# A change to a kernel

A Trainium2 kernel in raw Bass. Each change is traced through the code before it is run; then its result is given, and at the end why.

## The inputs

From the reference program:

~~~python
kernel_name = 'mk_conv_preact_d2_conv_nchw512_r4_75d9f8'
~~~

The reference program's inputs, by name, type and shape:

~~~text
x: float32 [32, 128, 28, 28]
L0_conv_weight: float32 [128, 128, 3, 3]
L0_conv_bias: float32 [128]
L0_conv_mask_weight: float32 [128]
L0_conv_filter: float32 [128, 1]
L1_conv_ln_w: float32 [128]
L1_conv_ln_b: float32 [128]
L1_conv_q_w: float32 [128, 128]
L1_conv_k_w: float32 [128, 128]
L1_conv_v_w: float32 [128, 128]
L1_conv_o_w: float32 [128, 128]
L1_conv_W1: float32 [8, 16, 16]
L1_conv_b1: float32 [8, 1, 16]
L1_conv_ttt_ln_w: float32 [8, 16]
L1_conv_ttt_ln_b: float32 [8, 16]
L1_conv_lr_w: float32 [8, 1, 128]
L1_conv_lr_b: float32 [8, 1, 1]
L1_conv_tok_idx_delta: float32 [16]
L1_conv_post_w: float32 [128]
L1_conv_post_b: float32 [128]
~~~

## The kernel

This version passes the check below. Parts that the changes do not touch are left out, as marked.

~~~python
from contextlib import ExitStack
import numpy as np
import concourse.bass as bass
from concourse import mybir
ALU = mybir.AluOpType
ACT = mybir.ActivationFunctionType
AX = mybir.AxisListType
F32 = mybir.dt.float32
F16 = mybir.dt.float16
B, C, H, W = 32, 128, 28, 28
HW = H * W
PH, PW = H + 2, W + 2
GN_CH = 4
NH, HD, CS = 8, 16, 16
GB = 8
NG = B // GB
NCH = HW // CS
GP = 2
NS = NCH * GP
SC = GP * C
ROWS = 14
HALF = ROWS * W
RING = 24
FRONT = B - GB
CONV_SCALE = 256.0
W_SCALE = 256.0
STATE_SCALE = 16.0
ROUND = 12582912.0
PROJ = 3 * C + NH
# ... lines 30 to 37 left out
        self.sem, self.names = sem, names.split()
    def count(self, name, turn):
        return turn * len(self.names) + self.names.index(name) + 1
class Step:
    def __init__(self, sem):
        self.sem = sem
    def count(self, turn):
        return turn + 1
# ... lines 46 to 48 left out
    def sem(self, turn):
        return self.sems[turn % len(self.sems)]
    def count(self, turn):
        return (turn // len(self.sems) + 1) * self.each
class Carver:
    def __init__(self, raw):
        self.raw, self.at = raw, 0
# ... lines 56 to 69 left out
def program(nc, x, convw, vecs, wqkvl, wo, rows, w1b1, gmat, ramp, ident, causal, blk, invtok, rope, out):
    ctx = ExitStack()
    with ctx:
        def sb(name, shape, dt=F32):
            return ctx.enter_context(nc.sbuf_tensor(name, shape, dt))
        def sem(name):
            return ctx.enter_context(nc.semaphore(name))
        def steps(name, names):
            return Steps(sem(name), names)
        def step(name):
            return Step(sem(name + "_done"))
# ... lines 81 to 86 left out
        vec = sb("vec", [C, NVEC])
        row = sb("row", [128, NROW])
        rope_s = sb("rope_s", [128, 2, NCH, HD])
        ident_s = sb("ident_s", [128, 128])
        wo_s = sb("wo_s", [C, C])
        wo_p = sb("wo_p", [C, C])
        out_bias = sb("out_bias", [C, 1])
        bias = sb("bias", [128, PROJ])
        g2 = sb("g2", [128, C])
        blk16 = sb("blk16", [128, 128], F16)
        fold16 = sb("fold16", [128, CS], F16)
        tok = sb("tok", [128, CS])
        cmask = sb("cmask", [128, CS])
        wa16 = sb("wa16", [C, 4 * C], F16)
# ... lines 101 to 106 stand in the diff
        b16 = sb("b16", [128, GP, 2, 2, SC], F16)
        lssq = sb("lssq", [128, 2, GP])
        lstd = sb("lstd", [128, 2, GP])
        lrstd = sb("lrstd", [128, 2, GP])
        lgt = sb("lgt", [128, 3, 2, GP, NH])
        gate = sb("gate", [128, 3, 2, GP, NH])
        zs = sb("zs", [128, 4, GP * NH])
        m12 = sb("m12", [128, 2, GP * NH])
# ... lines 115 to 121 stand in the diff
        xres = late[:, 0:RING * HW].rearrange("c (b n) -> c b n", n=HW)
        second = Carver(late)
        mbd = second.cut([NG, NH, GB, CS, 2], F16)
        ktqt1 = second.cut([2, NG, NH, GB, CS, 2], F16)
        ktqt0 = second.cut([2, NG, NH, GB, CS, 2], F16)
        ktqt = [ktqt0, ktqt1]
        third = 4 * NH * GB * 2 * HD
        kq_sets = [kqk[:, 0:2 * third].rearrange("p (s b e) -> p s b e", b=GB, e=2 * HD),
                   kqk[:, third:3 * third].rearrange("p (s b e) -> p s b e", b=GB, e=2 * HD)]
        blocks = kqk[:, :].rearrange("p (o g h b d a) -> p o g h b d a", o=3, g=NG, h=NH, b=GB, a=2)
# ... lines 132 to 142 left out
        mean_m = tables.cut([128])
# ... lines 144 to 178 left out
        kqt16 = scan.cut([2, NG, NH, CS, 2], F16)
# ... lines 180 to 187 left out
        oo = scan.cut([SC])
        on = scan.cut([SC])
# ... lines 190 to 193 left out
        p_x = [bank("p_x0"), bank("p_x1")]
# ... lines 195 to 199 left out
        s_group = [sem(f"x_group_{q}_loaded") for q in range(NG)]
# ... lines 201 to 204 left out
        s_const = sem("constants_set")
        s_mwn = sem("mask_weight_prepared")
        s_prep = sem("tables_prepared")
        s_fold = sem("weights_folded")
        s_folded = sem("folded_weights_split")
        s_kq_zero = sem("kq_blocks_zeroed")
        s_kt_zero = [sem("kt_blocks_0_zeroed"), sem("kt_blocks_1_zeroed")]
        s_m_zero = sem("m_blocks_zeroed")
        s_x2 = [sem(f"x2_group_{q}_stored") for q in range(NG)]
# ... lines 214 to 226 left out
        xs_a = steps("image_scaled", "whole high")
# ... lines 228 to 232 left out
        kt_landed = landed("kt_blocks", 2, GB)
        qt_landed = landed("qt_blocks", 2, GB)
# ... lines 235 to 237 left out
        x_square_done = step("x_square")
        ln_root_done = step("ln_root")
# ... lines 240 to 245 stand in the diff
        rope_sum_done = step("rope_sum")
        qk_high_done = step("qk_high")
# ... lines 248 to 254 left out
        qt_copy_done = step("qt_copy")
# ... lines 256 to 265 left out
        z_rate_done = step("z_rate")
# ... lines 267 to 283 left out
        o_done = step("o")
# ... lines 285 to 290 left out
        o_sum_q_done = step("o_sum_q")
        post_stats_done = step("post_stats")
# ... lines 293 to 308 stand in the diff
            return ap.rearrange("p (h d) -> p h d", d=HD)
        def over_dims(ap):
            n = ap.shape[1]
            return ap.rearrange("p (h o) -> p h o", o=1).to_broadcast([128, n, HD])
        def over_pair(ap):
            return ap.rearrange("p (o c) -> p o c", o=1).to_broadcast([128, GP, C])
        def pair(ap):
            return ap.rearrange("p (g c) -> p g c", g=GP)
        def guard(f):
# ... lines 318 to 323 stand in the diff
                return []
            return [GB * q + k for k in ([i] if i < 4 else [4 + 2 * (i - 4), 5 + 2 * (i - 4)])]
        @block.sync
        def _(sp):
# ... lines 328 to 340 left out
            def x2_store(q):
                sp.wait_ge(ev_v.sem, ev_v.count("half1", GB * q + GB - 1))
                at = (GB * q) % RING
                if q == NG - 1:
                    sp.dma_start(x2_t.rearrange("b c n -> c b n"), xres[:, at:at + GB, :]).then_inc(s_x2[q], 16)
                else:
                    for k in range(GB):
                        sp.dma_start(x2_d[:, :, GB * q + k, :].rearrange("n c t -> c n t"),
                                     xres[:, at + k, :].rearrange("c (n t) -> c n t", t=CS)).then_inc(s_x2[q], 16)
            def xs_store(b):
                sp.wait_ge(xs_p.sem, xs_p.count(b))
                part = xs16[:, b % 2, :, :].rearrange("c n a -> c (n a)")
                if b >= FRONT:
                    sp.dma_start(xs_t[b - FRONT], part).then_inc(s_xs[b % 2], 16)
                else:
                    sp.dma_start(xs_d[:, :, b, :].rearrange("n c e -> c n e"),
                                 part.rearrange("c (n e) -> c n e", e=2 * CS)).then_inc(s_xs[b % 2], 16)
            for b in range(B):
                if b % GB == 0 and b > 0:
                    x2_store(b // GB - 1)
                for i in scaled_at(b):
                    xs_store(i)
                    if i < GB and i % 2 == 1:
                        if i == 1:
                            sp.wait_ge(s_x2[0], 16 * GB)
                        sp.wait_ge(xs_a.sem, xs_a.count("whole", i))
# ... lines 367 to 394 left out
            @guard_chunk
            def kq_spread(c):
# ... lines 397 to 404 left out
                    sp.wait_ge(grad_done.sem, grad_done.count(2 * c - 3))
                part = hl16[:, c % 2, :, :, :, :].rearrange("p o g (h d) a -> p (o g h) (d a)", d=HD)
# ... lines 407 to 418 stand in the diff
                if c < 2:
                    sp.wait_ge(s_kt_zero[c], 1)
# ... lines 421 to 435 stand in the diff
                sp.wait_ge(m_high_done.sem, m_high_done.count(c))
                if c == 0:
                    sp.wait_ge(s_m_zero, 1)
                else:
                    sp.wait_ge(o_done.sem, o_done.count(2 * c - 1))
                part = mc16.rearrange("p (s t) a -> p s (t a)", t=CS)
                whole = mbd.rearrange("p g h b t a -> p (g h) b (t a)")
                for b in range(GB):
                    at = slice(b * CS, (b + 1) * CS)
                    sp.dma_start(whole[at, :, b, :], part[at]).then_inc(m_landed.sem(c), 16)
# ... lines 446 to 452 stand in the diff
                turn(k)
            for k in range(2):
                sp.wait_ge(y_stored.sem(NCH - 1 - k), y_stored.count(NCH - 1 - k))
        @block.gpsimd
        def _(pool):
            pool.memset(pad[:, :, :, :, :], 0.0).then_inc(s_const, 1)
            pool.memset(eps_s[:, 0:1], 1e-5).then_inc(s_const, 1)
# ... lines 460 to 465 stand in the diff
                c = ab[:, b % 2, 1, :].rearrange("p (o j) -> p o j", o=1).to_broadcast([C, H, W])
                pool.tensor_tensor(mk.rearrange("p (i j) -> p i j", j=W), a, c, ALU.add).then_inc(cv_p.sem, 1)
            def relu_low(b):
                pool.wait_ge(cv_s.sem, cv_s.count("high", b))
                pool.tensor_tensor(pad[:, b % 2, 1, 1:H + 1, 1:W + 1], xm[:, b % 2, :].rearrange("p (i j) -> p i j", j=W),
                                   pad[:, b % 2, 0, 1:H + 1, 1:W + 1], ALU.subtract).then_inc(cv_p.sem, 1)
            def scaled_low(b):
                pool.wait_ge(xs_a.sem, xs_a.count("high", b))
                pool.tensor_tensor(xs16[:, b % 2, :, 1], xs32[:, b % 2, :], xs16[:, b % 2, :, 0], ALU.subtract).then_inc(xs_p.sem, 1)
# ... lines 475 to 477 left out
            for b in range(B):
# ... lines 479 to 481 left out
                if b == 7:
                    pool.wait_ge(s_folded, N_FOLDED)
# ... lines 484 to 487 left out
            pool.wait_ge(xs_a.sem, xs_a.count("whole", 3 * GB - 1))
            pool.memset(ktqt0.rearrange("p o g h b t a -> p (o g h b t a)"), 0.0).then_inc(s_kt_zero[0], 1)
# ... lines 490 to 492 left out
            def o_scaled(s):
                pool.wait_ge(o_hat_done.sem, o_hat_done.count(s))
                pool.tensor_tensor(pair(oo), pair(oo), over_pair(row[:, R_G:R_G + C]), ALU.mult).then_inc(o_scaled_done.sem, 1)
            @guard
            def o_sum_q(s):
                pool.wait_ge(o_scaled_done.sem, o_scaled_done.count(s))
                pool.wait_ge(q_out_done.sem, q_out_done.count(s))
                pool.tensor_tensor(oo, oo, qo[:, s % 6, :], ALU.add).then_inc(o_sum_q_done.sem, 1)
            @guard
            def w_low(s):
                c, p = s // 2, s % 2
                pool.wait_ge(w_high_done.sem, w_high_done.count(s))
                pool.tensor_tensor(w16[:, p, (c + 1) % 2, 1, :], wst[:, p, :], w16[:, p, (c + 1) % 2, 0, :],
                                   ALU.subtract).then_inc(w_low_done.sem, 1)
            @guard
            def b_low(s):
                c, p = s // 2, s % 2
                pool.wait_ge(b_high_done.sem, b_high_done.count(s))
                pool.tensor_tensor(b16[:, p, (c + 1) % 2, 1, :], bst[:, p, :], b16[:, p, (c + 1) % 2, 0, :],
                                   ALU.subtract).then_inc(b_low_done.sem, 1)
# ... lines 513 to 519 left out
            def g_hat(s):
                pool.wait_ge(g_scaled_done.sem, g_scaled_done.count(s))
                pool.wait_ge(target_done.sem, target_done.count(s))
                pool.tensor_tensor(gp[:, 0, :], gp[:, 0, :], u[:, s % 4, :], ALU.add).then_inc(g_hat_done.sem, 1)
# ... lines 524 to 526 left out
                pool.tensor_tensor(gp[:, 1, :], gp[:, 0, :], xh, ALU.mult).then_inc(g_dot_done.sem, 1)
            @guard
            def g_both(s):
# ... lines 530 to 535 stand in the diff
                pool.wait_ge(norm_done.sem, norm_done.count(s))
                if s >= 1:
                    pool.wait_ge(rope_sum_done.sem, rope_sum_done.count(s - 1))
                part = heads(nrm[:, 0:2, :].rearrange("p o c -> p (o c)"))
                dst = heads(rb.rearrange("p o c -> p (o c)"))
                for lo, other in ((0, 8), (8, 0)):
                    table = rope_s[:, 1, n, lo:lo + 8].rearrange("p (o d) -> p o d", o=1).to_broadcast([128, 2 * GP * NH, 8])
                    mm = pool.tensor_tensor(dst[:, :, lo:lo + 8], part[:, :, other:other + 8], table, ALU.mult)
                mm.then_inc(rope_sin_done.sem, 1)
            @guard
            def rope_sum(s):
# ... lines 547 to 552 left out
                pool.tensor_tensor(qk.rearrange("p o c -> p (o c)"), ra.rearrange("p o c -> p (o c)"),
                                   rb.rearrange("p o c -> p (o c)"), ALU.add).then_inc(rope_sum_done.sem, 1)
            @guard
            def q_out(s):
# ... lines 557 to 559 left out
                pool.tensor_tensor(pair(qo[:, s % 6, :]), pair(qk[:, 0, :]), over_pair(row[:, R_B:R_B + C]), ALU.add).then_inc(q_out_done.sem, 1)
# ... lines 561 to 567 left out
            def target(s):
                pool.wait_ge(k_scaled_done.sem, k_scaled_done.count(s))
                pool.wait_ge(norm_done.sem, norm_done.count(s))
                pool.tensor_tensor(u[:, s % 4, :], u[:, s % 4, :], nrm[:, 2, :], ALU.subtract).then_inc(target_done.sem, 1)
            def turn(k):
                rope_sin(2 * k)
                o_scaled(2 * k - 6)
                o_sum_q(2 * k - 6)
                g_both(2 * k - 4)
                rope_sum(2 * k)
                k_scaled(2 * k)
                g_scaled(2 * k - 3)
                target(2 * k)
                g_hat(2 * k - 3)
# ... lines 582 to 587 stand in the diff
                o_sum_q(2 * k - 5)
                w_low(2 * k - 4)
# ... lines 590 to 601 left out
        def _(act):
            act.wait_ge(s_const, N_CONST)
            def gn_root(i, first, n):
                act.wait_ge(gn_p.sem, gn_p.count("var", i))
                act.activation(gstd[:, first:first + n], p_gn[:, B:B + n], ACT.Sqrt, bias=eps_s[:, 0:1]).then_inc(gn_s.sem, 1)
            def normalise(b):
                if b >= 4:
                    act.wait_ge(cv_v.sem, cv_v.count("masked", b - 4))
                act.activation(gx[:, b % 4, :], image_of(b), ACT.Identity, bias=gshift[:, b:b + 1],
                               scale=gscale[:, b:b + 1]).then_inc(cv_g.sem, 1)
            def add_bias(b):
                act.wait_ge(cv_g.sem, cv_g.count("gx", b))
                act.activation(image_of(b), image_of(b), ACT.Identity, bias=vec[:, V_BIAS:V_BIAS + 1]).then_inc(cv_g.sem, 1)
            def relu(b):
# ... lines 616 to 620 left out
                act.activation(pad[:, b % 2, 0, 1:H + 1, 1:W + 1], xm[:, b % 2, :].rearrange("p (i j) -> p i j", j=W),
                               ACT.Copy).then_inc(cv_s.sem, 1)
            def scaled(b):
# ... lines 624 to 626 left out
                act.activation(xs32[:, b % 2, :], image_of(b), ACT.Identity, bias=gshift[:, b:b + 1],
                               scale=gscale[:, b:b + 1]).then_inc(xs_a.sem, 1)
                act.wait_ge(xs_a.sem, xs_a.count("whole", b))
# ... lines 630 to 664 left out
            def x_square(s):
# ... lines 666 to 668 left out
                for k in range(GP):
                    last = act.activation(p_j[k][:, 3 * C:4 * C], p_j[k][:, 3 * C:4 * C], ACT.Square, accum_out=lssq[:, s % 2, k:k + 1])
                last.then_inc(x_square_done.sem, 1)
            @guard
            def ln_root(s):
# ... lines 674 to 676 left out
                act.activation(lstd[:, s % 2, :], lssq[:, s % 2, :], ACT.Sqrt, bias=eps_s[:, 3:4],
                               scale=W_SCALE * W_SCALE / C).then_inc(ln_root_done.sem, 1)
            @guard
            def qk_high(s):
# ... lines 681 to 683 left out
                    act.wait_ge(kq_landed.sem(c - 2), kq_landed.count(c - 2))
                for o in range(2):
# ... lines 686 to 698 stand in the diff
                                      p_kt[:, :].rearrange("p (g a n) -> p g a n", g=GP, a=2), ACT.Copy)
            @guard
            def kt_copy(s):
                c = s // 2
                act.wait_ge(fold_k_done.sem, fold_k_done.count(s))
                if c >= 1:
                    act.wait_ge(kt_landed.sem(c - 1), kt_landed.count(c - 1))
                turned_copy(s, 1).then_inc(kt_copy_done.sem, 1)
            @guard
            def qt_copy(s):
                c = s // 2
                act.wait_ge(fold_q_done.sem, fold_q_done.count(s))
                if c >= 1:
                    act.wait_ge(qt_landed.sem(c - 1), qt_landed.count(c - 1))
# ... lines 713 to 718 stand in the diff
                    act.wait_ge(m_landed.sem(c - 1), m_landed.count(c - 1))
                act.activation(mc16[:, :, 0], p_m[:, :], ACT.Copy).then_inc(m_high_done.sem, 1)
            @guard
            def z_square(s):
# ... lines 723 to 725 left out
                act.activation(sq, p_x[s % 2][:, 0:SC], ACT.Square).then_inc(z_square_done.sem, 1)
            @guard
            def z_root(s):
# ... lines 729 to 731 left out
                act.activation(zs[:, 1, :], zs[:, 0, :], ACT.Sqrt, bias=eps_s[:, 2:3], scale=1.0 / HD).then_inc(z_root_done.sem, 1)
            @guard
            def w_high(s):
                c, p = s // 2, s % 2
                act.wait_ge(w_step_done.sem, w_step_done.count(s))
                if s >= 2:
                    act.wait_ge(o_done.sem, o_done.count(s - 2))
                act.activation(w16[:, p, (c + 1) % 2, 0, :], wst[:, p, :], ACT.Copy).then_inc(w_high_done.sem, 1)
            @guard
            def b_high(s):
                c, p = s // 2, s % 2
                act.wait_ge(b_step_done.sem, b_step_done.count(s))
                if s >= 2:
                    act.wait_ge(o_done.sem, o_done.count(s - 2))
                act.activation(b16[:, p, (c + 1) % 2, 0, :], bst[:, p, :], ACT.Copy).then_inc(b_high_done.sem, 1)
            @guard
            def g_high(s):
                act.wait_ge(g_rated_done.sem, g_rated_done.count(s))
                if s >= 2:
                    act.wait_ge(o_done.sem, o_done.count(s - 2))
                    act.wait_ge(grad_done.sem, grad_done.count(s - 2))
                act.activation(g16[:, s % 2, 0, :], gr, ACT.Copy).then_inc(g_high_done.sem, 1)
            @guard
            def o_square(s):
                act.wait_ge(o_done.sem, o_done.count(s))
                if s >= 1:
                    act.wait_ge(o_sum_done.sem, o_sum_done.count(s - 1))
                act.activation(sqo, p_y[:, 0:SC], ACT.Square).then_inc(o_square_done.sem, 1)
            @guard
            def o_root(s):
# ... lines 762 to 764 left out
                act.activation(osm[:, 1, :], osm[:, 0, :], ACT.Sqrt, bias=eps_s[:, 2:3], scale=1.0 / HD).then_inc(o_root_done.sem, 1)
            @guard
            def post_root(s):
                if s >= 1:
                    act.wait_ge(post_inverse_done.sem, post_inverse_done.count(s - 1))
                act.wait_ge(post_aggr_done.sem, post_aggr_done.count(s))
# ... lines 771 to 782 stand in the diff
                act.wait_ge(post_turn_done.sem, post_turn_done.count(s))
                if s >= 1:
                    act.wait_ge(out_project_done.sem, out_project_done.count(s - 1))
                act.activation(ont, p_out[:, 0:SC], ACT.Copy).then_inc(post_copy_done.sem, 1)
            @guard_chunk
            def y_store(c):
                act.wait_ge(final_done.sem, final_done.count(2 * c + 1))
                act.dma_start(out[:, :, CS * c:CS * (c + 1)].rearrange("b c n -> c b n"), xr[:, c % 2, :, :]).then_inc(y_stored.sem(c), 16)
            @guard_chunk
            def xr_load(c):
                if c == 0:
                    for q in range(NG):
                        act.wait_ge(s_x2[q], 16 if q == NG - 1 else 16 * GB)
# ... lines 796 to 799 left out
                act.dma_start(xr[:, c % 2, FRONT:B, :], x2_t[:, :, CS * c:CS * (c + 1)].rearrange("b c n -> c b n")).then_inc(xr_landed.sem(c), 16)
            def turn(k):
# ... lines 802 to 812 left out
                b_high(2 * k - 6)
                qt_copy(2 * k - 4)
# ... lines 815 to 820 stand in the diff
                o_square(2 * k - 6)
                qk_high(2 * k - 1)
# ... lines 823 to 825 left out
                ln_root(2 * k)
                z_square(2 * k - 4)
# ... lines 828 to 834 stand in the diff
                z_square(2 * k - 3)
            for k in range(NCH + 5):
                turn(k)
        @block.vector
        def _(dve):
# ... lines 840 to 847 left out
            def gn_centre(i, first, n):
                cols = slice(first, first + n)
                dve.wait_ge(gn_p.sem, gn_p.count("mean", i))
                dve.tensor_tensor(mean_off[:, cols], mv[:, cols, 0], p_gn[:, 0:n], ALU.subtract).then_inc(gn_v.sem, 1)
# ... lines 852 to 854 left out
                dve.tensor_tensor(cmb[:, cols], cmb[:, cols], mv[:, cols, 1], ALU.add).then_inc(gn_v.sem, 1)
            def gn_scale(i, first, n):
                cols = slice(first, first + n)
                dve.wait_ge(gn_s.sem, gn_s.count(i))
                dve.reciprocal(gscale[:, cols], gstd[:, cols]).then_inc(gn_v.sem, 1)
                dve.wait_ge(gn_v.sem, gn_v.count("scale", i))
# ... lines 861 to 865 left out
            def mask_sums(b):
# ... lines 867 to 870 left out
                dve.tensor_reduce(rc[:, 0, :], img2, AX.X, ALU.add).then_inc(cv_v.sem, 1)
                dve.tensor_reduce(rc[:, 1, :], img2.rearrange("c i j -> c j i"), AX.X, ALU.add).then_inc(cv_v.sem, 1)
# ... lines 873 to 910 left out
            def mask_absd(b):
                dve.wait_ge(cv_v.sem, cv_v.count("dist", b))
                flat = ab[:, b % 2, :, :].rearrange("c a i -> c (a i)")
# ... lines 914 to 929 left out
            def add_conv(b, h):
                dve.wait_ge(cv_t.sem, cv_t.count(f"half{h}", b))
                dve.wait_ge(cv_g.sem, cv_g.count("bias", b))
                part = image_of(b)[:, h * HALF:(h + 1) * HALF]
# ... lines 934 to 978 left out
            dve.scalar_tensor_tensor(out=convw16[:, 1, :, :], in0=convw_s, scalar=CONV_SCALE,
                                     in1=convw16[:, 0, :, :], op0=ALU.mult, op1=ALU.subtract).then_inc(cw.sem, 1)
# ... lines 981 to 1000 left out
            for state, halves in ((wst, w16), (bst, b16)):
                prepared(dve.tensor_copy(halves[:, :, 0, 0, :], state[:, :, :]))
                prepared(dve.tensor_tensor(halves[:, :, 0, 1, :], state[:, :, :], halves[:, :, 0, 0, :], ALU.subtract))
# ... lines 1004 to 1006 left out
            prepared(dve.tensor_scalar(ln_rep, ident_s[:, :], 0.0, vec[:, V_LNB:V_LNB + 1], ALU.mult, ALU.add))
            prepared(dve.tensor_scalar(mean_m, ident_s[:, :], 0.0, 1.0 / C, ALU.mult, ALU.add))
            prepared(dve.tensor_scalar(wa16[:, 3 * C:4 * C], ident_s[:, :], -1.0 / C, None, ALU.add))
            prepared(dve.tensor_scalar(wo_p[:, :], wo_s[:, :], vec[:, V_PW:V_PW + 1], None, ALU.mult))
            assert done[0] == N_PREP, done[0]
            def fold_weights():
                n = [0]
                def folded(ins):
# ... lines 1015 to 1021 stand in the diff
                folded(dve.tensor_tensor(bias[:, 3 * C:PROJ], p_y[:, 3 * C:PROJ], row[:, R_LRB:R_LRB + NH], ALU.add))
                folded(dve.tensor_tensor(whi, wc, p_x[0][:, 0:PROJ], ALU.subtract))
                folded(dve.tensor_scalar(wa16[:, 0:3 * C], whi[:, 0:3 * C], W_SCALE, None, ALU.mult))
                folded(dve.scalar_tensor_tensor(out=wb16[:, :], in0=whi[:, 0:3 * C], scalar=W_SCALE, in1=wa16[:, 0:3 * C],
                                                op0=ALU.mult, op1=ALU.subtract))
                folded(dve.tensor_scalar(wl16[:, 0, :], whi[:, 3 * C:PROJ], W_SCALE, None, ALU.mult))
# ... lines 1028 to 1033 stand in the diff
                n, e = b + 2, b - 1
                turn = i == 4 and q < NG - 1
                second_turn = i == 1 and q > 0
                ahead = i < 4 and q < NG - 1
                c, d = GB * (q + 1) + 2 * i, GB * (q + 1) + 2 * i + 1
                if ahead and q + 1 < NG - 1:
                    dve.wait_ge(s_group[q + 1], 16)
                if ahead and q + 1 == NG - 1:
# ... lines 1042 to 1097 left out
            def zero_late():
                dve.wait_ge(xs_a.sem, xs_a.count("whole", B - 1))
# ... lines 1100 to 1102 left out
                dve.memset(ktqt1.rearrange("p o g h b t a -> p (o g h b t a)"), 0.0).then_inc(s_kt_zero[1], 1)
                dve.memset(mbd.rearrange("p g h b t a -> p (g h b t a)"), 0.0).then_inc(s_m_zero, 1)
            @guard
            def ln_inverse(s):
                dve.wait_ge(ln_root_done.sem, ln_root_done.count(s))
                if s >= 2:
                    dve.wait_ge(norm_done.sem, norm_done.count(s - 2))
                    dve.wait_ge(rate_scaled_done.sem, rate_scaled_done.count(s // 2 - 1))
                dve.reciprocal(lrstd[:, s % 2, :], lstd[:, s % 2, :]).then_inc(ln_inverse_done.sem, 1)
            @guard
            def norm(s):
# ... lines 1114 to 1118 left out
                for k in range(GP):
                    last = dve.scalar_tensor_tensor(out=nrm[:, :, k * C:(k + 1) * C], in0=p_j[k][:, 0:3 * C].rearrange("p (o c) -> p o c", c=C),
                                                    scalar=lrstd[:, s % 2, k:k + 1],
                                                    in1=bias[:, 0:3 * C].rearrange("p (o c) -> p o c", c=C), op0=ALU.mult, op1=ALU.add)
                last.then_inc(norm_done.sem, 1)
            @guard_chunk
            def rate_scaled(c):
# ... lines 1126 to 1137 stand in the diff
                dve.wait_ge(norm_done.sem, norm_done.count(s))
                if s >= 1:
                    dve.wait_ge(rope_sum_done.sem, rope_sum_done.count(s - 1))
                table = rope_s[:, 0, n, :].rearrange("p (o d) -> p o d", o=1).to_broadcast([128, 2 * GP * NH, HD])
# ... lines 1142 to 1144 left out
            def qk_low(s):
                c, g = s // 2, GP * (s % 2)
                dve.wait_ge(qk_high_done.sem, qk_high_done.count(s))
                for o in range(2):
                    at = o if c % 2 == 1 else 1 - o
                    last = dve.tensor_tensor(hl16[:, c % 2, at, g:g + GP, :, 1], pair(qk[:, o, :]),
                                             hl16[:, c % 2, at, g:g + GP, :, 0], ALU.subtract)
                last.then_inc(qk_low_done.sem, 1)
            @guard_chunk
            def m_mask(c):
                dve.wait_ge(k_dot_q_done.sem, k_dot_q_done.count(c))
                dve.scalar_tensor_tensor(out=heads(p_m[:, :]), in0=heads(p_m[:, :]), scalar=1.0,
                                         in1=cmask[:, :].rearrange("p (o c) -> p o c", o=1).to_broadcast([128, NG * NH, CS]),
                                         op0=ALU.add, op1=ALU.mult).then_inc(m_mask_done.sem, 1)
            @guard_chunk
            def m_low(c):
                dve.wait_ge(m_high_done.sem, m_high_done.count(c))
                dve.tensor_tensor(mc16[:, :, 1], p_m[:, :], mc16[:, :, 0],
                                  ALU.subtract).then_inc(m_low_done.sem, 1)
            @guard
            def z_sum(s):
# ... lines 1166 to 1168 left out
                dve.tensor_reduce(zs[:, 0, :], heads(sq), AX.X, ALU.add).then_inc(z_sum_done.sem, 1)
            @guard
            def z_inverse(s):
                if s >= 1:
                    dve.wait_ge(z_hat_done.sem, z_hat_done.count(s - 1))
                    dve.wait_ge(z_rate_done.sem, z_rate_done.count(s - 1))
                dve.wait_ge(z_root_done.sem, z_root_done.count(s))
                dve.reciprocal(zs[:, 2, :], zs[:, 1, :]).then_inc(z_inverse_done.sem, 1)
# ... lines 1177 to 1222 left out
            def b_step(s):
# ... lines 1224 to 1227 left out
                dve.scalar_tensor_tensor(out=bst[:, p, :], in0=gr, scalar=tok[:, CS - 1:CS], in1=bst[:, p, :],
                                         op0=ALU.mult, op1=ALU.add).then_inc(b_step_done.sem, 1)
            @guard
            def w_step(s):
# ... lines 1232 to 1235 left out
                dve.scalar_tensor_tensor(out=wst[:, p, :], in0=p_x[p][:, SC:2 * SC], scalar=tok[:, CS - 1:CS], in1=wst[:, p, :],
                                         op0=ALU.mult, op1=ALU.add).then_inc(w_step_done.sem, 1)
            @guard
            def o_sum(s):
# ... lines 1240 to 1242 left out
                dve.tensor_reduce(osm[:, 0, :], heads(sqo), AX.X, ALU.add).then_inc(o_sum_done.sem, 1)
            @guard
            def o_inverse(s):
# ... lines 1246 to 1248 left out
                dve.reciprocal(osm[:, 2, :], osm[:, 1, :]).then_inc(o_inverse_done.sem, 1)
            @guard
            def o_hat(s):
                dve.wait_ge(o_inverse_done.sem, o_inverse_done.count(s))
                if s >= 1:
                    dve.wait_ge(post_norm_done.sem, post_norm_done.count(s - 1))
                dve.tensor_tensor(heads(oo), heads(p_y[:, 0:SC]), over_dims(osm[:, 2, :]), ALU.mult).then_inc(o_hat_done.sem, 1)
            @guard
            def post_stats(s):
                if s >= 1:
                    dve.wait_ge(post_aggr_done.sem, post_aggr_done.count(s - 1))
                dve.wait_ge(o_sum_q_done.sem, o_sum_q_done.count(s))
                for k in range(GP):
                    last = dve.bn_stats(ost[:, k, :], oo[:, k * C:(k + 1) * C])
                last.then_inc(post_stats_done.sem, 1)
# ... lines 1264 to 1270 stand in the diff
                last.then_inc(post_aggr_done.sem, 1)
            @guard
            def post_inverse(s):
# ... lines 1274 to 1289 stand in the diff
                dve.wait_ge(out_project_done.sem, out_project_done.count(s))
                dve.wait_ge(xr_landed.sem(c), xr_landed.count(c))
                part = xr[:, c % 2, p * GP * GB:(p + 1) * GP * GB, :].rearrange("c b t -> c (b t)")
                dve.scalar_tensor_tensor(out=part, in0=p_out[:, SC:2 * SC], scalar=out_bias[:, 0:1], in1=part,
                                         op0=ALU.add, op1=ALU.add).then_inc(final_done.sem, 1)
            def turn(k):
# ... lines 1296 to 1311 left out
                o_sum(2 * k - 6)
                qk_low(2 * k - 1)
# ... lines 1314 to 1320 stand in the diff
                z_hat(2 * k - 4)
                final(2 * k - 8)
# ... lines 1323 to 1328 left out
                g_along(2 * k - 4)
                g_centre(2 * k - 4)
# ... lines 1331 to 1336 stand in the diff
                ln_inverse(2 * k + 1)
                z_hat(2 * k - 3)
# ... lines 1339 to 1347 stand in the diff
                turn(k)
        @block.tensor
        def _(pe):
# ... lines 1351 to 1366 left out
            def fold_tables():
                pe.wait_ge(s_prep, N_PREP)
# ... lines 1369 to 1374 stand in the diff
            gn_var(0, 0, GB)
            pe.wait_ge(cw.sem, cw.count("low", 0))
            pe.wait_ge(s_const, N_CONST)
            for b in range(B):
                i, q = b % GB, b // GB
                turn = i == 4 and q < NG - 1
# ... lines 1381 to 1398 left out
            pe.wait_ge(s_folded, N_FOLDED)
# ... lines 1400 to 1438 left out
            def fold(s, part_of):
                c, g = s // 2, GP * (s % 2)
                pe.wait_ge(kq_landed.sem(c), kq_landed.count(c))
                for k in range(GP):
                    for a in range(2):
                        for h in range(NH):
                            at = ((k * 2 + a) * NH + h) * CS
# ... lines 1446 to 1462 left out
            def k_dot_q(c):
# ... lines 1464 to 1468 left out
                for g in range(NG):
                    for h in range(NH):
                        at = g * C + h * CS
# ... lines 1472 to 1478 left out
            def on_state(dst, s, o):
                c, p = s // 2, s % 2
                for k in range(GP):
                    g = GP * p + k
                    for h in range(NH):
                        at = slice(k * C + h * HD, k * C + (h + 1) * HD)
# ... lines 1485 to 1499 left out
            def grad(s):
                c, p = s // 2, s % 2
                pe.wait_ge(g_low_done.sem, g_low_done.count(s))
                for k in range(GP):
                    g = GP * p + k
                    for h in range(NH):
                        at = slice(k * C + h * HD, k * C + (h + 1) * HD)
# ... lines 1507 to 1511 left out
            def outputs(s):
# ... lines 1513 to 1520 left out
                for k in range(GP):
                    g = GP * p + k
                    for h in range(NH):
                        at = slice(k * C + h * HD, k * C + (h + 1) * HD)
# ... lines 1525 to 1605 left out
~~~

## The check

Each version is built for the chip and then run in the instruction-level simulator with its race detector on. The run must end, and the outputs must be finite and agree with the reference within bounds. A version can fail by a data race, a semaphore race, a deadlock, NaN or inf, wrong values, a read of memory that it has not written, or a refusal by the build. The simulator fills memory that was never written with NaN and refuses most reads of bytes that still belong to an earlier tile.

## Change 1, to the kernel above

~~~diff
--- before.py
+++ after.py
@@ -101,6 +101,7 @@
         wb16 = sb("wb16", [C, 3 * C], F16)
         wl16 = sb("wl16", [C, 2, NH], F16)
         eps_s = sb("eps_s", [128, 4])
+        inv_e = sb("inv_e", [128, 1])
         wst = sb("wst", [128, GP, SC])
         bst = sb("bst", [128, GP, SC])
         w16 = sb("w16", [128, GP, 2, 2, SC], F16)
@@ -115,7 +116,7 @@
         osm = sb("osm", [128, 3, GP * NH])
         ost = sb("ost", [128, GP, 6])
         omv = sb("omv", [128, GP, 2])
-        ostd = sb("ostd", [128, 3, GP])
+        ostd = sb("ostd", [128, 2, GP])
         late = sb("late", [128, 20480])
         kqk = sb("kqk", [128, 3 * 4 * NH * GB * 2 * HD], F16)
         work = sb("work", [128, 13312])
@@ -240,6 +241,8 @@
         ln_inverse_done = step("ln_inverse")
         norm_done = step("norm")
         rate_scaled_done = step("rate_scaled")
+        rate_power_done = step("rate_power")
+        rate_denominator_done = step("rate_denominator")
         rate_gate_done = step("rate_gate")
         rope_cos_done = step("rope_cos")
         rope_sin_done = step("rope_sin")
@@ -293,16 +296,15 @@
         post_aggr_done = step("post_aggr")
         post_root_done = step("post_root")
         post_inverse_done = step("post_inverse")
-        post_shift_done = step("post_shift")
         post_norm_done = step("post_norm")
         post_turn_done = step("post_turn")
         post_copy_done = step("post_copy")
         out_project_done = step("out_project")
         final_done = step("final")
         block = ctx.enter_context(nc.Block())
-        N_CONST = 5
+        N_CONST = 6
         N_PREP = 23
-        N_FOLDED = 10
+        N_FOLDED = 11
         def image_of(b):
             return xres[:, b % RING, :]
         def heads(ap):
@@ -318,6 +320,9 @@
             return lambda s, *k: f(s, *k) if 0 <= s < NS else None
         def guard_chunk(f):
             return lambda c, *k: f(c, *k) if 0 <= c < NCH else None
+        def turned_parts(c, o):
+            part = kqt16[:, o, :, :, :, :].rearrange("p g h t a -> p (g h) (t a)")
+            return part, ktqt[c % 2][:, o, :, :, :, :, :].rearrange("p g h b t a -> p (g h) b (t a)")
         def scaled_at(b):
             q, i = (b - 2) // GB - 1, (b - 2) % GB
             if q < 0 or i > 5:
@@ -407,12 +412,6 @@
                 for b in range(GB):
                     at = slice(b * CS, (b + 1) * CS)
                     sp.dma_start(kq_sets[c % 2][at, :, b, :], part[at]).then_inc(kq_landed.sem(c), 16)
-            def turned_spread(c, o, landed_sem):
-                part = kqt16[:, o, :, :, :, :].rearrange("p g h t a -> p (g h) (t a)")
-                whole = ktqt[c % 2][:, o, :, :, :, :, :].rearrange("p g h b t a -> p (g h) b (t a)")
-                for b in range(GB):
-                    at = slice(b * CS, (b + 1) * CS)
-                    sp.dma_start(whole[at, :, b, :], part[at]).then_inc(landed_sem, 16)
             @guard_chunk
             def kt_spread(c):
                 sp.wait_ge(kt_copy_done.sem, kt_copy_done.count(2 * c + 1))
@@ -421,15 +420,10 @@
                 else:
                     sp.wait_ge(z_done.sem, z_done.count(2 * c - 3))
                     sp.wait_ge(k_dot_q_done.sem, k_dot_q_done.count(c - 2))
-                turned_spread(c, 1, kt_landed.sem(c))
-            @guard_chunk
-            def qt_spread(c):
-                sp.wait_ge(qt_copy_done.sem, qt_copy_done.count(2 * c + 1))
-                if c < 2:
-                    sp.wait_ge(s_kt_zero[c], 1)
-                else:
-                    sp.wait_ge(o_done.sem, o_done.count(2 * c - 3))
-                turned_spread(c, 0, qt_landed.sem(c))
+                part, whole = turned_parts(c, 1)
+                for b in range(GB):
+                    at = slice(b * CS, (b + 1) * CS)
+                    sp.dma_start(whole[at, :, b, :], part[at]).then_inc(kt_landed.sem(c), 16)
             @guard_chunk
             def m_spread(c):
                 sp.wait_ge(m_low_done.sem, m_low_done.count(c))
@@ -446,7 +440,6 @@
             def turn(k):
                 m_spread(k - 4)
                 kt_spread(k - 3)
-                qt_spread(k - 3)
                 kq_spread(k - 2)
                 xs_next(k)
             for k in range(NCH + 4):
@@ -460,6 +453,7 @@
             pool.memset(eps_s[:, 1:2], 1e-6).then_inc(s_const, 1)
             pool.memset(eps_s[:, 2:3], 1e-6 * STATE_SCALE * STATE_SCALE).then_inc(s_const, 1)
             pool.memset(eps_s[:, 3:4], 1e-5 * W_SCALE * W_SCALE).then_inc(s_const, 1)
+            pool.memset(inv_e[:, :], 0.36787944117144233).then_inc(s_const, 1)
             def mask_sum(b):
                 pool.wait_ge(cv_v.sem, cv_v.count("col_part", b))
                 a = ab[:, b % 2, 0, :].rearrange("p (i o) -> p i o", o=1).to_broadcast([C, H, W])
@@ -530,6 +524,11 @@
                 pool.wait_ge(g_centre_done.sem, g_centre_done.count(s))
                 pool.wait_ge(g_along_done.sem, g_along_done.count(s))
                 pool.tensor_tensor(gp[:, 0, :], gp[:, 0, :], gp[:, 1, :], ALU.subtract).then_inc(g_both_done.sem, 1)
+            @guard_chunk
+            def rate_power(c):
+                pool.wait_ge(rate_scaled_done.sem, rate_scaled_done.count(c))
+                l = lgt[:, c % 3, :, :, :].rearrange("p a g h -> p (a g h)")
+                pool.tensor_tensor(l, inv_e[:, 0:1].to_broadcast([128, NG * NH]), l, ALU.pow).then_inc(rate_power_done.sem, 1)
             @guard
             def rope_sin(s):
                 n = s // 2
@@ -582,6 +581,7 @@
                 g_dot(2 * k - 3)
                 q_out(2 * k)
                 rope_sin(2 * k + 1)
+                rate_power(k - 1)
                 o_scaled(2 * k - 5)
                 g_both(2 * k - 3)
                 b_low(2 * k - 4)
@@ -686,13 +686,6 @@
                     at = o if c % 2 == 1 else 1 - o
                     last = act.activation(hl16[:, c % 2, at, g:g + GP, :, 0], pair(qk[:, o, :]), ACT.Copy)
                 last.then_inc(qk_high_done.sem, 1)
-            @guard_chunk
-            def rate_gate(c):
-                act.wait_ge(rate_scaled_done.sem, rate_scaled_done.count(c))
-                if c >= 3:
-                    act.wait_ge(z_rate_done.sem, z_rate_done.count(2 * (c - 3) + 1))
-                act.activation(gate[:, c % 3, :, :, :].rearrange("p a g h -> p (a g h)"),
-                               lgt[:, c % 3, :, :, :].rearrange("p a g h -> p (a g h)"), ACT.Sigmoid).then_inc(rate_gate_done.sem, 1)
             def turned_copy(s, o):
                 g = GP * (s % 2)
                 return act.activation(kqt16[:, o, g:g + GP, :, :, :].rearrange("p g h t a -> p g a (h t)"),
@@ -713,6 +706,17 @@
                     act.wait_ge(k_dot_q_done.sem, k_dot_q_done.count(c - 1))
                 turned_copy(s, 0).then_inc(qt_copy_done.sem, 1)
             @guard_chunk
+            def qt_spread(c):
+                act.wait_ge(qt_copy_done.sem, qt_copy_done.count(2 * c + 1))
+                if c < 2:
+                    act.wait_ge(s_kt_zero[c], 1)
+                else:
+                    act.wait_ge(o_done.sem, o_done.count(2 * c - 3))
+                part, whole = turned_parts(c, 0)
+                for b in range(GB):
+                    at = slice(b * CS, (b + 1) * CS)
+                    act.dma_start(whole[at, :, b, :], part[at]).then_inc(qt_landed.sem(c), 16)
+            @guard_chunk
             def m_high(c):
                 act.wait_ge(m_mask_done.sem, m_mask_done.count(c))
                 if c >= 1:
@@ -771,12 +775,11 @@
                 act.activation(ostd[:, 0, :], omv[:, :, 1], ACT.Sqrt, bias=eps_s[:, 1:2]).then_inc(post_root_done.sem, 1)
             @guard
             def post_norm(s):
-                act.wait_ge(post_shift_done.sem, post_shift_done.count(s))
+                act.wait_ge(post_inverse_done.sem, post_inverse_done.count(s))
                 if s >= 1:
                     act.wait_ge(post_turn_done.sem, post_turn_done.count(s - 1))
                 for k in range(GP):
-                    last = act.activation(on[:, k * C:(k + 1) * C], oo[:, k * C:(k + 1) * C], ACT.Identity, bias=ostd[:, 2, k:k + 1],
-                                          scale=ostd[:, 1, k:k + 1])
+                    last = act.activation(on[:, k * C:(k + 1) * C], oo[:, k * C:(k + 1) * C], ACT.Copy, scale=ostd[:, 1, k:k + 1])
                 last.then_inc(post_norm_done.sem, 1)
             @guard
             def post_copy(s):
@@ -815,6 +818,7 @@
                 y_store(k - 5)
                 w_high(2 * k - 6)
                 qt_copy(2 * k - 3)
+                qt_spread(k - 2)
                 g_high(2 * k - 5)
                 post_copy(2 * k - 8)
                 x_square(2 * k)
@@ -828,7 +832,6 @@
                 w_high(2 * k - 5)
                 z_root(2 * k - 4)
                 post_norm(2 * k - 7)
-                rate_gate(k - 1)
                 m_high(k - 2)
                 xr_load(k - 3)
                 x_square(2 * k + 1)
@@ -1015,7 +1018,7 @@
                     n[0] += 1
                     ins.then_inc(s_folded, 1)
                     dve.wait_ge(s_folded, n[0])
-                dve.wait_ge(s_fold, 3)
+                dve.wait_ge(s_fold, 4)
                 folded(dve.tensor_tensor(ln_rep, row[:, R_G:R_G + C], row[:, R_B:R_B + C], ALU.mult))
                 folded(dve.tensor_copy(bias[:, 0:2 * C], p_y[:, 0:2 * C]))
                 folded(dve.tensor_tensor(bias[:, 2 * C:3 * C], p_y[:, 2 * C:3 * C], ln_rep, ALU.subtract))
@@ -1028,6 +1031,7 @@
                 folded(dve.scalar_tensor_tensor(out=wl16[:, 1, :], in0=whi[:, 3 * C:PROJ], scalar=W_SCALE, in1=wl16[:, 0, :],
                                                 op0=ALU.mult, op1=ALU.subtract))
                 folded(dve.tensor_copy(out_bias[:, :], p_x[1][:, 0:1]))
+                folded(dve.tensor_tensor(wo_p[:, :], wo_p[:, :], p_x[1][:, SC:SC + C], ALU.subtract))
                 assert n[0] == N_FOLDED
             def image(b):
                 i, q = b % GB, b // GB
@@ -1126,12 +1130,25 @@
                 dve.wait_ge(rate_project_done.sem, rate_project_done.count(c))
                 dve.wait_ge(ln_inverse_done.sem, ln_inverse_done.count(GP * c + 1))
                 if c >= 3:
-                    dve.wait_ge(rate_gate_done.sem, rate_gate_done.count(c - 3))
+                    dve.wait_ge(rate_denominator_done.sem, rate_denominator_done.count(c - 3))
                 for g in range(NG):
                     last = dve.scalar_tensor_tensor(out=lgt[:, c % 3, g // GP, g % GP, :], in0=p_m[:, g * NH:(g + 1) * NH],
                                                     scalar=lrstd[:, g // GP, g % GP:g % GP + 1], in1=bias[:, 3 * C:PROJ],
                                                     op0=ALU.mult, op1=ALU.add)
                 last.then_inc(rate_scaled_done.sem, 1)
+            @guard_chunk
+            def rate_denominator(c):
+                dve.wait_ge(rate_power_done.sem, rate_power_done.count(c))
+                if c >= 3:
+                    dve.wait_ge(z_rate_done.sem, z_rate_done.count(2 * (c - 3) + 1))
+                dve.tensor_scalar(gate[:, c % 3, :, :, :].rearrange("p a g h -> p (a g h)"),
+                                  lgt[:, c % 3, :, :, :].rearrange("p a g h -> p (a g h)"), 1.0, None,
+                                  ALU.add).then_inc(rate_denominator_done.sem, 1)
+            @guard_chunk
+            def rate_gate(c):
+                dve.wait_ge(rate_denominator_done.sem, rate_denominator_done.count(c))
+                flat = gate[:, c % 3, :, :, :].rearrange("p a g h -> p (a g h)")
+                dve.reciprocal(flat, flat).then_inc(rate_gate_done.sem, 1)
             @guard
             def rope_cos(s):
                 n = s // 2
@@ -1264,7 +1281,7 @@
             @guard
             def post_aggr(s):
                 if s >= 1:
-                    dve.wait_ge(post_shift_done.sem, post_shift_done.count(s - 1))
+                    dve.wait_ge(post_root_done.sem, post_root_done.count(s - 1))
                 dve.wait_ge(post_stats_done.sem, post_stats_done.count(s))
                 for k in range(GP):
                     last = dve.bn_aggr(omv[:, k, :], ost[:, k, :])
@@ -1274,16 +1291,7 @@
                 dve.wait_ge(post_root_done.sem, post_root_done.count(s))
                 if s >= 1:
                     dve.wait_ge(post_norm_done.sem, post_norm_done.count(s - 1))
-                    dve.wait_ge(post_shift_done.sem, post_shift_done.count(s - 1))
                 dve.reciprocal(ostd[:, 1, :], ostd[:, 0, :]).then_inc(post_inverse_done.sem, 1)
-            @guard
-            def post_shift(s):
-                dve.wait_ge(post_inverse_done.sem, post_inverse_done.count(s))
-                dve.wait_ge(post_aggr_done.sem, post_aggr_done.count(s))
-                if s >= 1:
-                    dve.wait_ge(post_norm_done.sem, post_norm_done.count(s - 1))
-                dve.scalar_tensor_tensor(out=ostd[:, 2, :], in0=omv[:, :, 0], scalar=-1.0, in1=ostd[:, 1, :],
-                                         op0=ALU.mult, op1=ALU.mult).then_inc(post_shift_done.sem, 1)
             @guard
             def final(s):
                 c, p = s // 2, s % 2
@@ -1314,7 +1322,6 @@
                 post_inverse(2 * k - 7)
                 w_step(2 * k - 5)
                 z_sum(2 * k - 4)
-                post_shift(2 * k - 7)
                 o_inverse(2 * k - 6)
                 z_inverse(2 * k - 4)
                 ln_inverse(2 * k)
@@ -1331,6 +1338,7 @@
                 m_low(k - 2)
                 post_stats(2 * k - 6)
                 z_sum(2 * k - 3)
+                rate_denominator(k - 1)
                 post_aggr(2 * k - 6)
                 g_rated(2 * k - 4)
                 z_inverse(2 * k - 3)
@@ -1339,9 +1347,9 @@
                 z_rate(2 * k - 3)
                 post_inverse(2 * k - 6)
                 g_low(2 * k - 4)
+                rate_gate(k - 1)
                 o_sum(2 * k - 5)
                 b_step(2 * k - 4)
-                post_shift(2 * k - 6)
                 if k == 1:
                     zero_late()
             for k in range(NCH + 5):
@@ -1369,6 +1377,7 @@
                 pe.matmul(p_y[:, 0:PROJ], ln_rep, wg, start=True, stop=True).then_inc(s_fold, 1)
                 pe.matmul(p_x[0][:, 0:PROJ], mean_m, wc, start=True, stop=True).then_inc(s_fold, 1)
                 pe.matmul(p_x[1][:, 0:1], wo_s[:, :], vec[:, V_PB:V_PB + 1], start=True, stop=True).then_inc(s_fold, 1)
+                pe.matmul(p_x[1][:, SC:SC + C], mean_m, wo_p[:, :], start=True, stop=True).then_inc(s_fold, 1)
             pe.wait_ge(s_first, 48)
             pe.wait_ge(bn1.sem, bn1.count("aggr", GB - 1))
             gn_mean(0, 0, GB)
~~~

### Trace

1. Hunks in order.
- A buffer `inv_e` [128,1] is added. `ostd` shrinks from [128,3,GP] to [128,2,GP].
- Semaphores `rate_power` and `rate_denominator` are added and `post_shift` goes. `N_CONST` 5→6, `N_FOLDED` 10→11.
- `turned_parts` is hoisted. `qt_spread` moves from sync turn `k` (index k-3) to the scalar queue (index k-2).
- Pool gains the `inv_e` memset and `rate_power(c)`, called after `rope_sin(2 * k + 1)`.
- Scalar loses `rate_gate`. `post_norm` becomes Copy with a scale only.
- Vector folds a mean out of `wo_p`, gains `rate_denominator` and `rate_gate`, and loses `post_shift`. The waits of `post_aggr` and `post_inverse` change.
- Tensor adds a fourth matmul into `p_x[1][:, SC:SC + C]`.

2. Constants. The visible memsets on `s_const` are `pad`, `eps_s` columns 0 to 3 (column 0 and 1 to 3), then `inv_e`, so 6 = `N_CONST`. `rate_power` reads `inv_e` on the engine that wrote it. It waits on `rate_scaled_done`, which comes after tensor work that itself waited for `s_const` at `N_CONST`. The memset is therefore ordered first.

3. The folds. `s_fold` receives one increment more and `dve.wait_ge(s_fold, 4)` matches it. `folded` is called once more, giving 11. The matmul computes mean_m.T @ wo_p, with mean_m = 1/C everywhere, so every row holds the column mean over input channels. Subtracting it centres `wo_p`. With x·r projected through centred weights, the term -mean·r vanishes, so dropping the shift is algebraically right. Columns 256..383 of `p_x[1]` are disjoint from column 0. The second `start=True` clears only bits, and no accumulation is open there. The matmul reads `wo_p` after `pe.wait_ge(s_prep, N_PREP)`, and `wo_p` is among the prepared writes.

4. `ostd` and `omv`. Remaining columns used are 0 and 1. `post_aggr(s)` overwrites `omv`, whose only remaining printed reader is `post_root(s-1)`, and it now waits on `post_root_done`. `post_inverse(s)` overwrites column 1, read by `post_norm(s-1)`, and still waits for that. `post_root(s)` overwrites column 0 after `post_inverse_done.count(s - 1)`. These close.

5. `qt_spread` on the scalar queue. At turn k it follows `qt_copy(2 * k - 3)`, and c = k-2 waits `qt_copy_done.count(2k-3)`, which is that copy. For c ≥ 2 it waits `o_done.count(2k-7)`, and `g_high(2 * k - 5)`, next in the same scalar turn, already waits for that same count. For c = 0 or 1 it waits `s_kt_zero[c]`. Vector issues `s_kt_zero[1]` from `zero_late` at the end of its turn 1, and Pool issues the other before its turns. `qt_copy` guards the source with `qt_landed` of c-1. Nothing closes a cycle here.

6. Gate arithmetic. `inv_e` to the power l is e^(-l), plus 1, then reciprocal, which is the sigmoid. `lgt[:, c % 3]` flattens to 2·2·8 = 32 = NG·NH, the broadcast's width. The operands are in SBUF, as Pool needs. The Trainium skill does not say whether Pool takes `pow`.

7. Gate hazards. `rate_scaled(c)` for c ≥ 3 waits `rate_denominator(c-3)`, the last reader of that `lgt` slot. `rate_denominator(c)` for c ≥ 3 waits `z_rate(2(c-3)+1)`, the same wait the removed scalar `rate_gate` had. At turn k, `z_rate(2 * k - 3)` needs chunk k-2, whose `rate_gate` was issued in vector turn k-1. No slot fault shows.

8. Progress between Pool and vector. Question: what must Pool have passed before `rate_power(k-1)`? Its queue is FIFO, and in turn k the lines read
`rope_sin(2 * k + 1)`
`rate_power(k - 1)`.
`rope_sin(s)` contains `pool.wait_ge(norm_done.sem, norm_done.count(s))`. So `rate_power(k-1)` cannot start before norm(2k+1) completes.

9. Where norm(2k+1) can complete. `norm` is a vector function whose scalar is `lrstd[:, s % 2, k:k + 1]`, written by `ln_inverse(s)`. Its wait lines are left out, but index 2k+1 needs `ln_inverse(2k+1)`'s value. In the vector turn, the order after the change is
`m_low(k - 2)`, `post_stats(2 * k - 6)`, `z_sum(2 * k - 3)`, `rate_denominator(k - 1)`, `post_aggr(2 * k - 6)`, `g_rated(2 * k - 4)`, `z_inverse(2 * k - 3)`, `ln_inverse(2 * k + 1)`.
The remainder of the turn is fully printed: `z_hat`, `z_rate`, `post_inverse`, `g_low`, `rate_gate`, `o_sum`, `b_step`, and at k = 1 `zero_late`. It has no `norm`. So norm(2k+1) is issued in vector turn k+1 at the earliest.

10. Run k = 0. `rate_denominator(-1)` and `rate_power(-1)` are guarded out by `0 <= c < NCH`. Vector issues `ln_inverse(1)` and goes on to turn 1, where norm(1) releases Pool's `rope_sin(1)`.

11. Run k = 1. Vector reaches `rate_denominator(0)` and stops at `dve.wait_ge(rate_power_done.sem, rate_power_done.count(0))`, i.e. ≥ 1. Pool turn 1 passes `rope_sin(2)` and the rest, then meets `rope_sin(3)`, which waits norm_done ≥ 4. norm(3) needs `ln_inverse(3)`, which lies behind `rate_denominator(0)` on the vector queue. `rate_power(0)` lies behind `rope_sin(3)`. Each queue waits for the other.

12. Could the unseen part of the vector turn hold norm(3) before `rate_denominator(0)`? Then it would precede `ln_inverse(3)` and use an unwritten statistic or hang by itself, and the prior version passes. Could the hidden Pool loop shift alignment? The cycle is stated in indices (rope_sin(3) before rate_power(0), rate_denominator(0) before ln_inverse(3)), both within one turn body, so a loop offset does not break it. Pool's later half indeed runs with the next vector turn: `o_sum_q(2 * k - 5)` feeds a post_stats index that vector reaches only in turn k+1.

13. Is it timing dependent? No. Vector is an in-order queue, and neither wait has another incrementer in the printed lines. Previously `rate_gate(k-1)` sat on the scalar engine and waited on no Pool step directly.

14. Weighing. Folding, post-norm, the moved DMA and buffer reuse trace clean. Legality of Pool `pow` is an open lesser risk that would show at build. The hang in the first non-trivial turn is certain on every schedule. The forecast is that the run stops in a deadlock between Pool at `rope_sin(3)` and vector at `rate_denominator(0)`.

Verdict before the run: it deadlocks (chance of passing: 4 in 100).

### Result

The version deadlocked.

~~~text
DeadlockException: Deadlock detected!
simulate(): machine quiescent with 19 timeline(s) still parked — deadlock:
  Core 0: DVE waits for PL, PL waits for DVE.
  Core 0: DVE is stuck at I-14291 (TensorScalarPtr, kernel.py:1144): rate_power_done (Sem164) is 0 and must be >= 1. PL I-2341 (TensorTensor, kernel.py:531) would add 1, but comes 3 instructions after I-2337, where PL is stuck; 48 more instructions would add to it.
  Core 0: PL is stuck at I-2337 (EventSemaphore, just before kernel.py:542): norm_done (Sem162) is 3 and must be >= 4. DVE I-14309 (Tenso
~~~

## Trying a fix

Step 11 found it. DVE is stuck at `rate_denominator(0)`, with `rate_power_done` 0 against 1. PL is stuck in `rope_sin(3)`, with `norm_done` 3 against 4, three instructions before `rate_power(0)`. The message is cut while describing DVE's later instruction. `rate_power` must come earlier on Pool.

~~~diff
--- before.py
+++ after.py
@@ -574,4 +574,5 @@
                 o_sum_q(2 * k - 6)
                 g_both(2 * k - 4)
+                rate_power(k - 1)
                 rope_sum(2 * k)
                 k_scaled(2 * k)
@@ -582,5 +583,4 @@
                 q_out(2 * k)
                 rope_sin(2 * k + 1)
-                rate_power(k - 1)
                 o_scaled(2 * k - 5)
                 g_both(2 * k - 3)
~~~

Pool now reaches `rate_power(k - 1)` after work fed by norm(2k), `o_hat` and `g_centre(2 * k - 4)`, all likely ahead of `rate_denominator(k - 1)` on the vector queue. It also precedes `g_scaled(2 * k - 3)`, which likely needs the later `z_hat(2 * k - 3)`. No count changes. The risks are the unseen place of `rate_scaled` and a race or wrong value from the power or the folded mean, which the early hang hid. Chance of passing: 85 in 100.

The patched version passed the check.

The run confirms that the wait cycle is gone and that no race, wrong value or later hang shows in the simulator; the patched version was not run on a chip. The patch cures the fault by issue order and drops no wait and no part of the change. In return, `rope_sum(2 * k)` and the Pool work after it now queue behind the power. The places of `norm`, `o_hat` and `rate_scaled` in the Vector turn, and `g_scaled`'s need of `z_hat`, were guesses at left-out lines.

## Why change 1 failed

The deciding rule is issue order in the code, plus the Trainium skill's PSUM page, which calls the Vector and GpSimd queues strict FIFO: an instruction queued behind a blocked wait cannot start, so it cannot release a wait on another queue either. Before the change, the gate ran on Scalar, and the printed Vector lines show no wait on the gate of chunk k-1 between `z_sum(2 * k - 3)` and `ln_inverse(2 * k + 1)`; the body of `g_rated` is left out. A chip would hang too, by the skill's hang page, which lists an unsatisfiable set of waits as a cause; not run.

The trace in hindsight. The forecast was right, and steps 8, 9 and 11 decided it.

Step 12 is inexact in "use an unwritten statistic": norm(3) reads `lrstd[:, 1, ...]`, already written by `ln_inverse(1)`, so it would be stale. The step's other branch, a hang, stands.

The place of `norm` in the Vector turn (step 9) was inferred, since its waits and call are left out; the message's count of 3 supports it. Step 12's remark on `post_stats` also rests on left-out calls. The open doubt in steps 6 and 14 about Pool `pow` is settled for build and simulator, because the patched version keeps that instruction; the chip is not run.

To carry over. When a change adds or moves a wait between in-order queues, list everything queued ahead of its producer, and check that neither that work nor the producer needs, directly or through another engine, work queued behind the waiting instruction.
